# A change to a kernel

A Trainium2 kernel in Tile for eight cores. Each change is traced through the code before it is run; then its result is given, and at the end why.

## The inputs

From the reference program:

~~~python
kernel_name = 'mk_adaln_d1_jaxref_r4_c55e5d'
_drawn_inputs = setup_float32
def setup_float32(seed: int=0):
    np.random.seed(seed)
    _w = jnp.asarray
    def _L0_attn_setup():
        import jax, jax.numpy as jnp
        import numpy as np
        B, T = (4, 512)
        D_MODEL = 256
        N_HEADS = 8
        HEAD_DIM = 64
        KV_LRANK = 64
        def _orthogonalize_per_head(w):
            chunks = w.reshape(N_HEADS, HEAD_DIM, D_MODEL)
            def ns(m):
                A = m @ m.T
                Bm = 1.5 * jnp.eye(HEAD_DIM, dtype=m.dtype) - 0.5 * A
                return Bm @ m
            return jax.vmap(ns)(chunks).reshape(w.shape)
        key = jax.random.key(0)
        ks = jax.random.split(key, 6)
        def lin(k, out_dim, in_dim):
            bound = 1.0 / np.sqrt(in_dim)
            return jax.random.uniform(k, (out_dim, in_dim), jnp.float32, -bound, bound)
        Wq = _orthogonalize_per_head(lin(ks[0], N_HEADS * HEAD_DIM, D_MODEL))
        return {'x': jax.random.normal(ks[1], (B, T, D_MODEL), jnp.float32), 'Wq': Wq, 'Wkv_down': lin(ks[2], KV_LRANK, D_MODEL), 'Wk_up': lin(ks[3], N_HEADS * HEAD_DIM, KV_LRANK), 'Wv_up': lin(ks[4], N_HEADS * HEAD_DIM, KV_LRANK), 'Wo': lin(ks[5], D_MODEL, N_HEADS * HEAD_DIM)}
    _L0_attn_in = _L0_attn_setup()
    def _L0_ffn_setup():
        import jax, jax.numpy as jnp
        import numpy as np
        R = 64
        key = jax.random.key(0)
        k1, k2, k3 = jax.random.split(key, 3)
        B, S, D_IN, D_OUT = (8, 1024, 256, 256)
        x = jax.random.normal(k1, (B, S, D_IN), dtype=jnp.float32)
        weight = jax.random.normal(k2, (D_OUT, D_IN), dtype=jnp.float32) * (1.0 / np.sqrt(D_IN))
        disha = jax.random.normal(k3, (R, D_OUT), dtype=jnp.float32) * 0.01
        return {'x': x, 'weight': weight, 'disha': disha}
    _L0_ffn_in = _L0_ffn_setup()
    _L0_c = _w((lambda *s: np.random.randn(*s).astype(np.float32) * 0.05)(16, 256))
    _L0_wmod = _w((lambda *s: np.random.randn(*s).astype(np.float32) * 0.05)(256, 6 * 256) * 256 ** (-0.5))
    _d = {'L0_attn_x': _L0_attn_in['x'], 'L0_attn_Wq': _L0_attn_in['Wq'], 'L0_attn_Wkv_down': _L0_attn_in['Wkv_down'], 'L0_attn_Wk_up': _L0_attn_in['Wk_up'], 'L0_attn_Wv_up': _L0_attn_in['Wv_up'], 'L0_attn_Wo': _L0_attn_in['Wo'], 'L0_ffn_weight': _L0_ffn_in['weight'], 'L0_ffn_disha': _L0_ffn_in['disha'], 'L0_c': _L0_c, 'L0_wmod': _L0_wmod}
    _x0 = _d['L0_attn_x']
    _d['L0_attn_x'] = jax.random.normal(jax.random.fold_in(jax.random.key(0), 1), (16, 1024, 256), dtype=_x0.dtype)
    del _x0
    return _d
def setup_float32(seed=0):
    import zlib
    import numpy as np
    out = dict(_drawn_inputs(seed))
    spreads = {}
    factors = {'L0_attn_Wq': 8.0,
     'L0_attn_Wkv_down': 8.0,
     'L0_attn_Wk_up': 8.0,
     'L0_attn_Wv_up': 8.0,
     'L0_attn_Wo': 8.0,
     'L0_ffn_weight': 5.997,
     'L0_ffn_disha': 37.496}
    for name, (base, spread) in spreads.items():
        noise = np.random.default_rng([zlib.crc32(name.encode()), seed]).standard_normal(out[name].shape)
        drawn = base * np.exp(spread * noise) if base else spread * noise
        out[name] = jnp.asarray(drawn.astype(out[name].dtype))
    for name, factor in factors.items():
        out[name] = (out[name] * factor).astype(out[name].dtype)
    return out
def setup_inputs():
    return {k: jnp.asarray(v).astype(jnp.bfloat16) for k, v in setup_float32(0).items()}
~~~

## The kernel

This version passes the check below.

~~~python
import concourse.tile as tile
from concourse import bass, mybir
from concourse.libnrt import (
    PhysicalAddress,
    get_dma_mask_from_physical,
    logical_to_physical_core_id,
)
from concourse.masks import make_identity
F32 = mybir.dt.float32
F16 = mybir.dt.float16
BF = mybir.dt.bfloat16
ACT = mybir.ActivationFunctionType
ALU = mybir.AluOpType
AX = mybir.AxisListType
ENG = mybir.EngineType
N_B = 2
EPS = 1e-5
def input_shard_spec():
    eight = ("core_a", "core_b", "hbm")
    return {
        "L0_attn_x": (eight, None, None),
        "L0_c": (eight, None),
    }
def kernel(tc, ins, outs):
    nc = tc.nc
    x = ins["L0_attn_x"]
    out = outs[0]
    with (
        tc.sbuf_pool(name="const", bufs=1) as const,
        tc.sbuf_pool(name="work", bufs=2) as work,
        tc.psum_pool(name="mx", bufs=2) as mxp,
        tc.psum_pool(name="sp", bufs=1) as sp,
        tc.psum_pool(name="acc", bufs=2) as accp,
    ):
        _body(tc, nc, ins, x, out, const, work, mxp, sp, accp)
def _body(tc, nc, ins, x, out, const, work, mxp, sp, accp):
    V, S, G, T = nc.vector, nc.scalar, nc.gpsimd, nc.tensor
    def ring():
        return mxp.tile([128, 2, 512], F32, tag="mx", name="mx")
    def acc(shape, dt=F32):
        return accp.tile(shape, dt, tag="acc", name="acc")
    xs = [const.tile([128, 4, 256], BF, name=f"x_{f}") for f in range(4)]
    def load_x(f):
        b, qh = divmod(f, 2)
        nc.sync.dma_start(
            xs[f][:],
            x[b, qh * 512 : (qh + 1) * 512, :].rearrange("(p t) d -> p t d", t=4),
        )
    cT = const.tile([128, 2, N_B], BF, name="cT")
    with nc.allow_non_contiguous_dma(reason="512 values of c, transposed"):
        for b in range(N_B):
            nc.scalar.dma_start(
                cT[:, :, b], ins["L0_c"][b, :].rearrange("(k p) -> p k", p=128)
            )
    S.preload_act_table_set("natural_log_exp_and_others")
    load_x(0)
    load_x(1)
    wd = const.tile([64, 256], BF, name="wd")
    nc.sync.dma_start(wd[:], ins["L0_attn_Wkv_down"][:, :])
    wmod = const.tile([128, 2, 1536], BF, name="wmod")
    wmod_v = ins["L0_wmod"].rearrange("(k p) n -> p k n", p=128)
    nc.sync.dma_start(wmod[:, :, 0:512], wmod_v[:, :, 0:512])
    wq = const.tile([128, 4, 256], BF, name="wq")
    nc.sync.dma_start(wq[:], ins["L0_attn_Wq"].rearrange("(k p) n -> p k n", p=128))
    wk = const.tile([128, 4, 64], BF, name="wk")
    nc.sync.dma_start(wk[:], ins["L0_attn_Wk_up"].rearrange("(k p) n -> p k n", p=128))
    load_x(2)
    load_x(3)
    nc.sync.dma_start(wmod[:, :, 512:1536], wmod_v[:, :, 512:1536])
    wo = const.tile([128, 2, 512], BF, name="wo")
    nc.sync.dma_start(wo[:], ins["L0_attn_Wo"].rearrange("(k p) n -> p k n", p=128))
    wv = const.tile([128, 4, 64], BF, name="wv")
    nc.sync.dma_start(wv[:], ins["L0_attn_Wv_up"].rearrange("(k p) n -> p k n", p=128))
    wf = const.tile([128, 2, 256], BF, name="wf")
    nc.sync.dma_start(wf[:], ins["L0_ffn_weight"].rearrange("(k p) n -> p k n", p=128))
    dish = const.tile([128, 256], BF, name="dish")
    for i in range(2):
        nc.sync.dma_start(dish[i * 64 : (i + 1) * 64, :], ins["L0_ffn_disha"][:, :])
    idf = const.tile([128, 128], F32, name="idf")
    make_identity(nc, idf[:])
    id16 = const.tile([128, 128], F16, name="id16")
    G.tensor_copy(id16[:], idf[:])
    idb = const.tile([128, 128], BF, name="idb")
    G.tensor_copy(idb[:], idf[:])
    ones = const.tile([128, 128], F16, name="ones")
    G.memset(ones[:], 0.0)
    G.memset(ones[0:1, :], 16.0)
    G.memset(ones[64:65, :], 16.0)
    N_M = 3
    mrow = []
    m16 = []
    for i in range(N_M):
        t = const.tile([128, 512], F16, name=f"mrow{i}")
        G.memset(t[:], 0.0)
        mrow.append(t)
        t = const.tile([128, 32], F16, name=f"m16_{i}")
        G.memset(t[:], 0.0)
        m16.append(t)
    def stats(src, mv, k):
        st = work.tile([128, 6], F32, tag="bnst", name="bnst", bufs=4)
        V.bn_stats(st[:], src)
        V.bn_aggr(mv[:, k, :], st[:])
    def rstd_of(mv, rs, ks):
        ln = work.tile([128, 8], F32, tag="lnv", name="lnv")
        S.activation(ln[:, ks], mv[:, ks, 1], ACT.Ln, bias=eps_t[:, 0:1])
        S.activation(rs[:, ks], ln[:, ks], ACT.Exp, scale=-0.5)
    eps_t = const.tile([128, 1], F32, name="eps_t")
    V.memset(eps_t[:], EPS)
    xn = [None, None]
    lnst = {}
    def ln1_stats(b, half):
        if half == 0:
            mv = work.tile([128, 8, 2], F32, tag="mv1", name="mv1")
            rs = work.tile([128, 8], F32, tag="rs1", name="rs1")
            nb = work.tile([128, 8], F32, tag="nb1", name="nb1")
            lnst[b] = mv, rs, nb
            xn[b] = work.tile([128, 8, 256], F16, tag="xn", name="xn", bufs=1)
        mv, rs, nb = lnst[b]
        for k in range(half * 4, half * 4 + 4):
            stats(xs[b * 2 + half][:, k % 4, :], mv, k)
        ks = slice(half * 4, half * 4 + 4)
        rstd_of(mv, rs, ks)
        V.scalar_tensor_tensor(
            nb[:, ks], mv[:, ks, 0], -1.0, rs[:, ks], ALU.mult, ALU.mult
        )
    def ln1_norm(b, half, on_act):
        mv, rs, nb = lnst[b]
        for i in range(4):
            k = half * 4 + i
            src = xs[b * 2 + half][:, i, :]
            if i in on_act:
                S.activation(
                    xn[b][:, k, :], src, ACT.Identity,
                    scale=rs[:, k : k + 1], bias=nb[:, k : k + 1],
                )
            else:
                V.tensor_scalar(
                    xn[b][:, k, :], src, mv[:, k, 0:1], rs[:, k : k + 1],
                    ALU.subtract, ALU.mult,
                )
    sil = const.tile([128, 2, N_B], F32, name="sil")
    sil_b = const.tile([128, 3, 2, N_B], BF, name="sil_b")
    modT = const.tile([128, 4, 2, N_B], F32, name="modT")
    gate = const.tile([128, 2, N_B, 256], F32, name="gate")
    def silu_c():
        cf = work.tile([128, 2, N_B], F32, tag="cf", name="cf", bufs=1)
        V.tensor_copy(cf[:], cT[:])
        e = work.tile([128, 2, N_B], F32, tag="ce", name="ce", bufs=1)
        V.tensor_scalar_max(e[:], cf[:], -80.0)
        S.activation(e[:], e[:], ACT.Exp, scale=-1.0)
        V.tensor_scalar_add(e[:], e[:], 1.0)
        V.reciprocal(e[:], e[:])
        V.tensor_mul(sil[:], cf[:], e[:])
        rem = work.tile([128, 2, N_B], F32, tag="crem", name="crem", bufs=1)
        V.tensor_copy(sil_b[:, 0], sil[:])
        V.tensor_sub(rem[:], sil[:], sil_b[:, 0])
        V.tensor_copy(sil_b[:, 1], rem[:])
        V.tensor_sub(rem[:], rem[:], sil_b[:, 1])
        V.tensor_copy(sil_b[:, 2], rem[:])
        G.tensor_copy(rep[:], sil_b[:].unsqueeze(4).to_broadcast([128, 3, 2, N_B, 128]))
    rep = work.tile([128, 3, 2, N_B, 128], BF, tag="x1b", name="silrep", bufs=1)
    def modulation_T(js):
        ps = acc([128, 2, 2, N_B])
        for i, j in enumerate(js):
            blk = (0, 1, 3, 4)[j]
            for c in range(2):
                n = 0
                for k in range(2):
                    for s in range(2):
                        T.matmul(
                            ps[:, i, c, :],
                            lhsT=wmod[:, k, blk * 256 + c * 128 : blk * 256 + (c + 1) * 128],
                            rhs=sil_b[:, s, k, :],
                            start=n == 0, stop=n == 3,
                        )
                        n += 1
        for i, j in enumerate(js):
            V.tensor_scalar_add(modT[:, j], ps[:, i], float(j % 2))
    def gates(b):
        ps = acc([128, 2, 256])
        for j, blk in enumerate((2, 5)):
            n = 0
            for k in range(2):
                for s in range(3):
                    T.matmul(
                        ps[:, j, :], lhsT=rep[:, s, k, b, :],
                        rhs=wmod[:, k, blk * 256 : (blk + 1) * 256],
                        start=n == 0, stop=n == 5,
                    )
                    n += 1
        g = work.tile([128, 2, 256], F32, tag="x1T", name="graw", bufs=1)
        S.copy(g[:], ps[:])
        pos = work.tile([128, 2, 256], F32, tag="oT", name="gpos")
        neg = work.tile([128, 2, 256], F32, tag="oT", name="gneg")
        G.tensor_scalar_max(pos[:], g[:], 0.25)
        G.tensor_scalar_min(neg[:], g[:], -0.25)
        G.tensor_scalar(g[:], g[:], 0.0, None, ALU.is_ge)
        G.tensor_sub(pos[:], pos[:], neg[:])
        G.tensor_mul(pos[:], pos[:], g[:])
        G.tensor_add(gate[:, :, b, :], pos[:], neg[:])
    wdT = const.tile([128, 2, 128], F16, name="wdT")
    A = const.tile([128, 2, 4, 2, 64], F16, name="A")
    Bg = [const.tile([128, 4, 256], F16, name=f"Bg{b}") for b in range(N_B)]
    sbrow = [const.tile([128, 256], F32, name=f"sbrow{b}") for b in range(N_B)]
    avg = const.tile([128, 128], F32, name="avg")
    G.memset(avg[:], 1.0 / 256.0)
    W2g = [const.tile([128, 2, 256], F16, name=f"W2g{b}") for b in range(N_B)]
    def weights_q():
        ps = acc([128, 2, 64], BF)
        for k in range(2):
            T.transpose(ps[:, k, :], wd[:, k * 128 : (k + 1) * 128], idb[0:64, 0:64])
        for i in range(2):
            S.copy(wdT[:, :, i * 64 : (i + 1) * 64], ps[:])
        pa = ring()
        for h in range(2):
            for c in range(2):
                for p in range(4):
                    T.matmul(
                        pa[:, h, c * 256 + p * 64 : c * 256 + (p + 1) * 64],
                        lhsT=wq[h * 64 : (h + 1) * 64, p, c * 128 : (c + 1) * 128],
                        rhs=wk[h * 64 : (h + 1) * 64, p, :],
                        start=True, stop=True,
                    )
        for h in range(2):
            S.mul(
                A[:, :, :, h, :],
                pa[:, h, :].rearrange("d (c p r) -> d c p r", c=2, p=4),
                0.125,
            )
    woT = const.tile([128, 4, 256], BF, name="woT")
    W2 = const.tile([128, 2, 256], F32, name="W2")
    Bw = {}
    def w_oT(half):
        ps = acc([128, 2, 256], BF)
        for j in range(2):
            for o in range(2):
                T.transpose(
                    ps[:, j, o * 128 : (o + 1) * 128],
                    wo[:, o, (half * 2 + j) * 128 : (half * 2 + j + 1) * 128],
                    idb[:],
                )
        S.copy(woT[:, half * 2 : half * 2 + 2, :], ps[:])
    def w_2():
        ps = acc([128, 2, 256], BF)
        for c in range(2):
            for o in range(2):
                T.transpose(
                    ps[:, c, o * 128 : (o + 1) * 128],
                    wf[:, o, c * 128 : (c + 1) * 128], idb[:],
                )
        S.copy(W2[:], ps[:])
        G.tensor_tensor(
            W2[:], W2[:], dish[:].unsqueeze(1).to_broadcast([128, 2, 256]), ALU.add
        )
    def w_B(half):
        if half == 0:
            Bw[0] = const.tile([128, 4, 256], F16, name="Bw")
        pb = acc([128, 2, 256])
        for j in range(2):
            p = half * 2 + j
            for h in range(2):
                hs = slice(h * 64, (h + 1) * 64)
                T.matmul(
                    pb[hs, j, :],
                    lhsT=wv[hs, p, :], rhs=woT[hs, p, :], start=True, stop=True,
                )
        S.copy(Bw[0][:, half * 2 : half * 2 + 2, :], pb[:])
    def w_Bg(b):
        for half in range(2):
            hs = slice(half * 2, half * 2 + 2)
            G.tensor_tensor(
                Bg[b][:, hs], Bw[0][:, hs],
                gate[:, 0, b, :].unsqueeze(1).to_broadcast([128, 2, 256]), ALU.mult,
            )
    wg_ = {}
    def w_f0(b):
        wg = work.tile([128, 2, 256], F32, tag="x1h", name="wg", bufs=1)
        wg_[b] = wg
        G.tensor_tensor(
            wg[:], W2[:],
            gate[:, 1, b, :].unsqueeze(1).to_broadcast([128, 2, 256]), ALU.mult,
        )
        w16 = work.tile([128, 2, 256], F16, tag="w16", name="w16", bufs=1)
        G.tensor_copy(w16[:], wg[:])
        rep2 = work.tile([128, 2, 128], F16, tag="sbrep", name="sbrep", bufs=1)
        G.tensor_copy(rep2[:], modT[:, 2, :, b].unsqueeze(2).to_broadcast([128, 2, 128]))
        for c in range(2):
            G.tensor_scalar(
                wg[:, c, :], wg[:, c, :], modT[:, 3, c, b : b + 1], None, ALU.mult
            )
        wg_[b] = wg, w16, rep2
    def w_f1(b):
        wg, w16, rep2 = wg_[b]
        ps = acc([128, 2, 256])
        for c in range(2):
            T.matmul(
                ps[:, 0, :], lhsT=rep2[:, c, :], rhs=w16[:, c, :],
                start=c == 0, stop=c == 1,
            )
        for c in range(2):
            T.matmul(
                ps[:, 1, :], lhsT=avg[:], rhs=wg[:, c, :], start=c == 0, stop=c == 1
            )
        S.copy(sbrow[b][:], ps[:, 0, :])
        cm = work.tile([128, 256], F32, tag="cm", name="cm", bufs=1)
        S.copy(cm[:], ps[:, 1, :])
        G.tensor_tensor(
            W2g[b][:], wg[:], cm[:].unsqueeze(1).to_broadcast([128, 2, 256]), ALU.subtract
        )
    hT, latd, lat16, latn = {}, {}, {}, {}
    def prep_hT(b, half):
        if half == 0:
            hT[b] = work.tile([128, 2, 1024], F16, tag="hT", name="hT")
        ps = acc([128, 2, 512], F16)
        for c in range(2):
            for k in range(4):
                T.transpose(
                    ps[:, c, k * 128 : (k + 1) * 128],
                    xn[b][:, half * 4 + k, c * 128 : (c + 1) * 128], id16[:],
                )
        for c in range(2):
            o = hT[b][:, c, half * 512 : (half + 1) * 512]
            if c == 0:
                V.tensor_scalar(
                    o, ps[:, c], modT[:, 1, c, b : b + 1], modT[:, 0, c, b : b + 1],
                    ALU.mult, ALU.add,
                )
            else:
                S.activation(
                    o, ps[:, c], ACT.Identity,
                    scale=modT[:, 1, c, b : b + 1], bias=modT[:, 0, c, b : b + 1],
                )
    lf = {}
    def prep_lat(b, th):
        if th == 0:
            lat16[b] = work.tile([128, 1024], F16, tag="lat16", name="lat16")
            lf[b] = work.tile([128, 1024], F32, tag="x1", name="lf")
        sl = slice(th * 512, (th + 1) * 512)
        ps = acc([128, 512])
        for c in range(2):
            T.matmul(
                ps[:], lhsT=wdT[:, c, :], rhs=hT[b][:, c, sl], start=c == 0, stop=c == 1
            )
        if b == 0:
            V.tensor_scalar_mul(lat16[b][:, sl], ps[:], 1.0 / 16.0)
        else:
            S.mul(lat16[b][:, sl], ps[:], 1.0 / 16.0)
        S.copy(lf[b][:, sl], ps[:])
    def prep_diff(b):
        d = work.tile([128, 1024], F16, tag="latd", name="latd")
        latd[b] = d
        eff = work.tile([128, 128], F32, tag="eff", name="eff", bufs=1)
        for c in range(8):
            sl = slice(c * 128, (c + 1) * 128)
            if c == 0:
                G.tensor_copy(d[:, sl], lf[b][:, sl])
                G.tensor_copy(eff[:], d[:, sl])
                continue
            G.tensor_sub(d[:, sl], lf[b][:, sl], eff[:])
            if c < 7:
                G.tensor_add(eff[:], eff[:], d[:, sl])
    def prep_latn(b):
        ln = work.tile([128, 8, 65], F16, tag="latn", name="latn")
        latn[b] = ln
        ps = acc([128, 8, 64])
        for k in range(8):
            for c in range(2):
                T.matmul(
                    ps[:, k, :], lhsT=hT[b][:, c, k * 128 : (k + 1) * 128],
                    rhs=wdT[:, c, 0:64], start=c == 0, stop=c == 1,
                )
        G.memset(ln[:, :, 64:65], 1.0)
        S.copy(ln[:, :, 0:64], ps[:])
    units = [(b, qh, p) for b in range(N_B) for qh in range(2) for p in range(4)]
    NU = len(units)
    qT, mp, P, O = {}, {}, {}, {}
    On = {}
    mt = {}
    HS = (slice(0, 64), slice(64, 128))
    def q_proj(u):
        b, qh, p = units[u]
        ps = acc([128, 512])
        for c in range(2):
            T.matmul(
                ps[:], lhsT=A[:, c, p, :, :].rearrange("d h r -> d (h r)"),
                rhs=hT[b][:, c, qh * 512 : (qh + 1) * 512],
                start=c == 0, stop=c == 1,
            )
        q = work.tile([128, 512], F16, tag="qT", name="qT", bufs=8)
        S.copy(q[:], ps[:])
        qT[u] = q
    def max_mm(u, i, h):
        b, qh, p = units[u]
        t, kh = i // 2, i % 2
        if (u, i) not in mt:
            mt[(u, i)] = mxp.tile([128, 2, 512], F32, tag="mx", name="mx")
        T.matmul(
            mt[(u, i)][:, h, :], lhsT=qT[u][HS[h], t * 128 : (t + 1) * 128],
            rhs=lat16[b][HS[h], kh * 512 : (kh + 1) * 512], start=True, stop=True,
        )
    def max_red(u, i):
        t, kh = i // 2, i % 2
        if i == 0:
            mp[u] = work.tile([128, 2, 2, 4], F32, tag="mp", name="mp", bufs=3)
        V.tensor_reduce(mp[u][:, kh, :, t], mt.pop((u, i))[:], AX.X, ALU.max, negate=True)
    def max_out(u):
        m = m16[u % N_M]
        V.tensor_tensor(
            m[:].rearrange("p (t e) -> p e t", e=8)[:, 0:2],
            mp[u][:, 0], mp[u][:, 1], ALU.min,
        )
        mT = work.tile([128, 32], F16, tag="mT", name="mT", bufs=3)
        V.transpose(mT[:], m[:])
        for h in range(2):
            nc.sync.dma_start(
                mrow[u % N_M][h * 64 : h * 64 + 1, :].rearrange(
                    "o (n i) -> o n i", n=16
                ),
                mT[:].rearrange("(n e) i -> e n i", e=8)[h],
            )
    def m_add(u, h):
        T.matmul(
            sbank[h][:], lhsT=ones[HS[h], :], rhs=mrow[u % N_M][HS[h], :],
            start=True, stop=False, skip_group_check=True,
        )
    sbank = [sp.tile([128, 512], F32, name=f"sbank{h}") for h in range(2)]
    def st_mm(u, c, h):
        b, qh, p = units[u]
        hs = HS[h]
        if c == 0:
            if h == 0:
                P[u] = work.tile([128, 8, 2, 512], F16, tag="P", name="P", bufs=2)
        T.matmul(
            sbank[h][:].rearrange("k (b t i) -> k b t i", b=4, t=4),
            lhsT=latd[b][hs, c * 128 : (c + 1) * 128],
            rhs=qT[u][hs, :].rearrange("r (t b i) -> r b t i", t=4, b=4),
            start=False, stop=True, skip_group_check=True,
        )
    def st_exp(u, c, h):
        S.activation(
            P[u][:, c, h, :].rearrange("k (t b i) -> k b t i", t=4, b=4),
            sbank[h][:].rearrange("k (b t i) -> k b t i", b=4, t=4), ACT.Exp,
        )
    def p_tile(u, ks, c, h, t):
        return P[u][ks, c, h, t * 128 : (t + 1) * 128]
    def av_mm(u, half, ts):
        b, qh, p = units[u]
        if half == 0 and 0 in ts:
            O[u] = [acc([128, 4, 65]) for h in range(2)]
        for t in ts:
            for c in range(8):
                for h in (half, 1 - half):
                    ks = HS[h ^ half]
                    T.matmul(
                        O[u][h][:, t, :], lhsT=p_tile(u, ks, c, h, t),
                        rhs=latn[b][ks, c, :],
                        start=half == 0 and c == 0 and t == 0,
                        stop=half == 1 and c == 7, skip_group_check=True,
                    )
    def av_stream(u, cs):
        b, qh, p = units[u]
        if 0 in cs:
            O[u] = [acc([128, 4, 65]) for h in range(2)]
        for c in cs:
            for h in range(2):
                for t in range(4):
                    T.matmul(
                        O[u][h][:, t, :], lhsT=p_tile(u, slice(0, 128), c, h, t),
                        rhs=latn[b][:, c, :],
                        start=c == 0 and t == 0, stop=c == 7, skip_group_check=True,
                    )
    of_ = {}
    def o_copy(u, h):
        if h == 0:
            of_[u] = work.tile([128, 2, 4, 65], F32, tag="of", name="of")
        S.copy(of_[u][:, h], O[u][h][:])
    def o_norm(u):
        b, qh, p = units[u]
        if p == 0:
            On[(b, qh)] = work.tile([128, 4, 8, 64], F16, tag="On", name="On")
        rc = work.tile([128, 2, 4], F32, tag="rc", name="rc")
        V.reciprocal(rc[:], of_[u][:, :, :, 64])
        for h in range(2):
            G.tensor_tensor(
                On[(b, qh)][:, :, p * 2 + h, :], of_[u][:, h, :, 0:64],
                rc[:, h].unsqueeze(2).to_broadcast([128, 4, 64]), ALU.mult,
            )
    def o_last(u):
        b, qh, p = units[u]
        rc = work.tile([128, 2, 4], F32, tag="rc", name="rc")
        for h in range(2):
            V.reciprocal(rc[:, h], O[u][h][:, :, 64])
            V.tensor_tensor(
                On[(b, qh)][:, :, p * 2 + h, :], O[u][h][:, :, 0:64],
                rc[:, h].unsqueeze(2).to_broadcast([128, 4, 64]), ALU.mult,
            )
    outsb = {}
    gbuf = [const.tile([128, 7, 4, 256], BF, name=f"gbuf{f}") for f in range(4)]
    oT, x1, x1h, x1b, x1T, mv2, rs2 = {}, {}, {}, {}, {}, {}, {}
    def ph_tr(f, tt, on_dve=False):
        b, qh = divmod(f, 2)
        ps = acc([128, 2, 4, 128], F16)
        for j in range(2):
            for p in range(4):
                T.transpose(
                    ps[:, j, p, :],
                    On[(b, qh)][:, tt * 2 + j, p * 2 : p * 2 + 2, :].rearrange(
                        "q h r -> q (h r)"
                    ),
                    id16[:],
                )
        oT[(f, tt)] = work.tile([128, 2, 4, 128], F16, tag="oT", name="oT")
        if on_dve:
            V.tensor_copy(oT[(f, tt)][:], ps[:])
        else:
            S.copy(oT[(f, tt)][:], ps[:])
    def ph_op(f, tt):
        b, qh = divmod(f, 2)
        if tt == 0:
            x1h[f] = work.tile([128, 4, 256], F16, tag="x1h", name="x1h", bufs=1)
            x1b[f] = work.tile([128, 4, 256], F32, tag="x1b", name="x1b", bufs=1)
            mv2[f] = work.tile([128, 8, 2], F32, tag="mv2", name="mv2")
            rs2[f] = work.tile([128, 8], F32, tag="rs2", name="rs2")
        po = acc([128, 2, 256])
        for j in range(2):
            for p in range(4):
                T.matmul(
                    po[:, j, :], lhsT=oT[(f, tt)][:, j, p, :], rhs=Bg[b][:, p, :],
                    start=p == 0, stop=p == 3,
                )
        ts = slice(tt * 2, tt * 2 + 2)
        V.tensor_tensor(x1h[f][:, ts, :], po[:], xs[f][:, ts, :], ALU.add)
        for t in (tt * 2, tt * 2 + 1):
            stats(x1h[f][:, t, :], mv2[f], t)
        G.tensor_tensor(
            x1b[f][:, ts, :], x1h[f][:, ts, :],
            sbrow[b][:].unsqueeze(1).to_broadcast([128, 2, 256]), ALU.add,
        )
    def ph_rs(f, tts):
        for tt in tts:
            rstd_of(mv2[f], rs2[f], slice(tt * 2, tt * 2 + 2))
    def ph_xt(f, tts=(0, 1)):
        n = len(tts)
        ps = acc([128, 2, n * 256], F16)
        for c in range(2):
            for i in range(2 * n):
                T.transpose(
                    ps[:, c, i * 128 : (i + 1) * 128],
                    x1h[f][:, tts[0] * 2 + i, c * 128 : (c + 1) * 128], id16[:],
                )
        if f not in x1T:
            x1T[f] = work.tile([128, 2, 512], F16, tag="x1T", name="x1T", bufs=1)
        S.copy(x1T[f][:, :, tts[0] * 256 : tts[0] * 256 + n * 256], ps[:])
    def ph_ff(f, tt):
        b, qh = divmod(f, 2)
        if tt == 0:
            outsb[f] = work.tile([128, 4, 256], BF, tag="ob", name="ob", bufs=3)
        pf = acc([128, 2, 256])
        for j in range(2):
            t = tt * 2 + j
            for c in range(2):
                T.matmul(
                    pf[:, j, :], lhsT=x1T[f][:, c, t * 128 : (t + 1) * 128],
                    rhs=W2g[b][:, c, :], start=c == 0, stop=c == 1,
                )
        for j in range(2):
            t = tt * 2 + j
            V.scalar_tensor_tensor(
                outsb[f][:, t, :], pf[:, j, :], rs2[f][:, t : t + 1], x1b[f][:, t, :],
                ALU.mult, ALU.add,
            )
    pieces = [(0, 0, 4), (1, 0, 4), (2, 0, 4), (3, 0, 2), (3, 2, 2)]
    def exchange(cc, send_i, store_is):
        def logical(arm, r):
            return logical_to_physical_core_id(
                arm.logical - arm.logical % 8 + r,
                arm.node_id_4 if hasattr(arm, "node_id_4") else 0,
                trn_type="TRN2",
            )
        for arm in tc.SwitchCoreId([ENG.Pool, ENG.SP], n=128):
            me = arm.logical % 8
            if me and send_i is not None:
                f, t0, nt = pieces[send_i]
                dst = logical(arm, 0)
                pa = PhysicalAddress.from_phys(dst, node_id=arm.pa.node_id)
                cc.remote_dma(
                    gbuf[f][:, me - 1, t0 : t0 + nt], outsb[f][:, t0 : t0 + nt],
                    remote_sem=cc.sems[send_i], pid=pa.pnc, routing_id=pa.rid,
                    dma_engine_mask=get_dma_mask_from_physical(arm.pa.phys, dst),
                )
            if not me:
                if send_i == 0:
                    cc.wait_entry_barrier(synchronizes=[gbuf[0][:]])
                for i in store_is:
                    f, t0, nt = pieces[i]
                    ts = slice(t0, t0 + nt)
                    view = out.rearrange("(r b) (q p t) d -> b q p r t d", b=N_B, q=2, t=4)[
                        f // 2, f % 2
                    ]
                    total = 0
                    for k in range(1, 8):
                        mask = get_dma_mask_from_physical(logical(arm, k), arm.pa.phys)
                        total += bin(mask).count("1")
                    nc.sync.dma_start(view[:, 0, ts], outsb[f][:, ts])
                    cc.wait_inc(cc.sems[i], total, acquire=[gbuf[f][:, :, ts]])
                    if nt == 4:
                        nc.sync.dma_start(
                            view[:, 1:8].rearrange("p r t d -> p r (t d)"),
                            gbuf[f][:].rearrange("p r t d -> p r (t d)"),
                        )
                    else:
                        nc.sync.dma_start(
                            view[:, 1:8, ts].rearrange("p r t d -> p r (t d)"),
                            gbuf[f][:, :, ts].rearrange("p r t d -> p r (t d)"),
                        )
    LAG = 12
    misc = {}
    def at(g, f, *args):
        misc.setdefault(g, []).append((f, args))
    def slot(u, c):
        return LAG + 8 * u + c
    with tc.collective(
        replica_groups=[list(range(8))], shared_outs=[g[:] for g in gbuf],
        sems=len(pieces),
    ) as cc:
        silu_c()
        ln1_stats(0, 0)
        ln1_norm(0, 0, (0, 1, 2, 3))
        ln1_stats(0, 1)
        modulation_T((0, 1))
        prep_hT(0, 0)
        ln1_norm(0, 1, (3,))
        weights_q()
        prep_hT(0, 1)
        for th in range(2):
            prep_lat(0, th)
        q_proj(0)
        prep_diff(0)
        ln1_stats(1, 0)
        ln1_stats(1, 1)
        at(0, q_proj, 1)
        at(1, ln1_norm, 1, 0, (0, 1, 2, 3))
        at(1, prep_latn, 0)
        at(2, ln1_norm, 1, 1, (0, 1, 2, 3))
        at(2, q_proj, 2)
        at(3, prep_hT, 1, 0)
        at(4, prep_hT, 1, 1)
        at(5, prep_lat, 1, 0)
        at(6, prep_lat, 1, 1)
        at(6, prep_diff, 1)
        at(7, prep_latn, 1)
        for u in range(3, 8):
            at(5 + u, q_proj, u)
        at(slot(0, 3), gates, 0)
        at(slot(0, 4), w_oT, 0)
        at(slot(0, 5), w_oT, 1)
        at(slot(0, 6), w_2)
        at(slot(0, 7), gates, 1)
        at(slot(1, 4), modulation_T, (2, 3))
        at(slot(1, 5), w_B, 0)
        at(slot(1, 6), w_B, 1)
        at(slot(1, 6), w_Bg, 0)
        at(slot(1, 7), w_f0, 0)
        at(slot(2, 6), w_f1, 0)
        at(slot(2, 7), w_Bg, 1)
        at(slot(3, 2), w_f0, 1)
        at(slot(3, 6), w_f1, 1)
        for u in range(8, NU):
            at(slot(u - 4, 5), q_proj, u)
        for f in range(3):
            v = 4 * f + 4
            at(slot(v, 7), ph_tr, f, 0)
            at(slot(v + 1, 5), ph_tr, f, 1)
            at(slot(v + 1, 6), ph_op, f, 0)
            at(slot(v + 1, 7), ph_op, f, 1)
            at(slot(v + 2, 2), ph_rs, f, (0, 1))
            at(slot(v + 2, 5), ph_xt, f)
            at(slot(v + 2, 6), ph_ff, f, 0)
            at(slot(v + 2, 7), ph_ff, f, 1)
            at(slot(v + 2, 7), exchange, cc, f, ())
            at(slot(v + 3, 7), exchange, cc, None, (f,))
        with tc.manual_schedule(engines={ENG.PE, ENG.Activation}):
            for g in range(LAG + NU * 8):
                m = divmod(g, 8) if g < NU * 8 else None
                st = divmod(g - LAG, 8) if g >= LAG else None
                u, c = st or (0, 0)
                if u and c in (1, 2):
                    av_mm(u - 1, 0, (c * 2 - 2, c * 2 - 1))
                if st and c == 0:
                    m_add(u, 0)
                    if m:
                        max_mm(*m, 1)
                    st_mm(u, c, 0)
                    m_add(u, 1)
                    st_exp(u, c, 0)
                    if m:
                        max_mm(*m, 0)
                    st_mm(u, c, 1)
                else:
                    if st:
                        st_mm(u, c, 0)
                    if m:
                        max_mm(*m, 1)
                    if st:
                        st_exp(u, c, 0)
                        st_mm(u, c, 1)
                    if m:
                        max_mm(*m, 0)
                if m:
                    max_red(*m)
                    if m[1] == 0 and m[0]:
                        max_out(m[0] - 1)
                    if g == NU * 8 - 1:
                        max_out(NU - 1)
                if st:
                    st_exp(u, c, 1)
                if u and c in (3, 4):
                    av_mm(u - 1, 1, (c * 2 - 6, c * 2 - 5))
                    if c == 4:
                        o_copy(u - 1, 0)
                if u and c == 5:
                    o_copy(u - 1, 1)
                    o_norm(u - 1)
                if u == NU - 1 and c >= 5:
                    av_stream(u, ((0, 1, 2), (3, 4, 5), (6,))[c - 5])
                for f, args in misc.get(g, ()):
                    f(*args)
            av_stream(NU - 1, (7,))
            o_last(NU - 1)
            ph_tr(3, 0)
            ph_tr(3, 1, True)
            ph_op(3, 0)
            ph_op(3, 1)
            ph_xt(3, (0,))
            ph_rs(3, (0,))
            ph_ff(3, 0)
            exchange(cc, 3, ())
            ph_xt(3, (1,))
            ph_rs(3, (1,))
            ph_ff(3, 1)
        exchange(cc, 4, (3, 4))
~~~

## The check

Each version is built for the chip and then run in the instruction-level simulator with its race detector on. The run must end, and the outputs must be finite and agree with the reference within bounds. A version can fail by a data race, a semaphore race, a deadlock, NaN or inf, wrong values, a read of memory that it has not written, or a refusal by the build. The simulator fills memory that was never written with NaN and refuses most reads of bytes that still belong to an earlier tile. Tile gives a tile its slot at its first write; tiles of one tag take their slots in the order in which the code first writes them, while other ready work may be reordered; a deadlock over slots is found when the kernel is built.

## Change 1, to the kernel above

~~~diff
--- before.py
+++ after.py
@@ -512,30 +512,33 @@
         oT[(f, tt)] = work.tile([128, 2, 4, 128], F16, tag="oT", name="oT")
         if on_dve:
             V.tensor_copy(oT[(f, tt)][:], ps[:])
-        else:
-            S.copy(oT[(f, tt)][:], ps[:])
-    def ph_op(f, tt):
+            return
+        S.copy(oT[(f, tt)][:, 0], ps[:, 0])
+        after.append(lambda: S.copy(oT[(f, tt)][:, 1], ps[:, 1]))
+    after = []
+    def ph_op(f, t):
         b, qh = divmod(f, 2)
-        if tt == 0:
+        if t == 0:
             x1h[f] = work.tile([128, 4, 256], F16, tag="x1h", name="x1h", bufs=1)
             x1b[f] = work.tile([128, 4, 256], F32, tag="x1b", name="x1b", bufs=1)
             mv2[f] = work.tile([128, 8, 2], F32, tag="mv2", name="mv2")
             rs2[f] = work.tile([128, 8], F32, tag="rs2", name="rs2")
-        po = acc([128, 2, 256])
-        for j in range(2):
-            for p in range(4):
-                T.matmul(
-                    po[:, j, :], lhsT=oT[(f, tt)][:, j, p, :], rhs=Bg[b][:, p, :],
-                    start=p == 0, stop=p == 3,
-                )
-        ts = slice(tt * 2, tt * 2 + 2)
-        V.tensor_tensor(x1h[f][:, ts, :], po[:], xs[f][:, ts, :], ALU.add)
-        for t in (tt * 2, tt * 2 + 1):
-            stats(x1h[f][:, t, :], mv2[f], t)
-        G.tensor_tensor(
-            x1b[f][:, ts, :], x1h[f][:, ts, :],
-            sbrow[b][:].unsqueeze(1).to_broadcast([128, 2, 256]), ALU.add,
-        )
+        po = acc([128, 256])
+        for p in range(4):
+            T.matmul(
+                po[:], lhsT=oT[(f, t // 2)][:, t % 2, p, :], rhs=Bg[b][:, p, :],
+                start=p == 0, stop=p == 3,
+            )
+        V.tensor_tensor(x1h[f][:, t, :], po[:], xs[f][:, t, :], ALU.add)
+        G.tensor_tensor(x1b[f][:, t, :], x1h[f][:, t, :], sbrow[b][:], ALU.add)
+    def ph_st(f, ts):
+        for t in ts:
+            st = work.tile([128, 6], F32, tag="bnst", name="bnst", bufs=4)
+            V.bn_stats(st[:], x1h[f][:, t, :])
+            st_[(f, t)] = st
+        for t in ts:
+            V.bn_aggr(mv2[f][:, t, :], st_[(f, t)][:])
+    st_ = {}
     def ph_rs(f, tts):
         for tt in tts:
             rstd_of(mv2[f], rs2[f], slice(tt * 2, tt * 2 + 2))
@@ -550,7 +553,12 @@
                 )
         if f not in x1T:
             x1T[f] = work.tile([128, 2, 512], F16, tag="x1T", name="x1T", bufs=1)
-        S.copy(x1T[f][:, :, tts[0] * 256 : tts[0] * 256 + n * 256], ps[:])
+        cs = slice(tts[0] * 256, tts[0] * 256 + n * 256)
+        if n == 1:
+            S.copy(x1T[f][:, :, cs], ps[:])
+            return
+        S.copy(x1T[f][:, 0, cs], ps[:, 0])
+        after.append(lambda: S.copy(x1T[f][:, 1, cs], ps[:, 1]))
     def ph_ff(f, tt):
         b, qh = divmod(f, 2)
         if tt == 0:
@@ -570,7 +578,7 @@
                 ALU.mult, ALU.add,
             )
     pieces = [(0, 0, 4), (1, 0, 4), (2, 0, 4), (3, 0, 2), (3, 2, 2)]
-    def exchange(cc, send_i, store_is):
+    def exchange(cc, send_i, store_is, part=None):
         def logical(arm, r):
             return logical_to_physical_core_id(
                 arm.logical - arm.logical % 8 + r,
@@ -601,18 +609,16 @@
                     for k in range(1, 8):
                         mask = get_dma_mask_from_physical(logical(arm, k), arm.pa.phys)
                         total += bin(mask).count("1")
-                    nc.sync.dma_start(view[:, 0, ts], outsb[f][:, ts])
+                    if part == 0:
+                        nc.sync.dma_start(view[:, 0, ts], outsb[f][:, ts])
                     cc.wait_inc(cc.sems[i], total, acquire=[gbuf[f][:, :, ts]])
-                    if nt == 4:
-                        nc.sync.dma_start(
-                            view[:, 1:8].rearrange("p r t d -> p r (t d)"),
-                            gbuf[f][:].rearrange("p r t d -> p r (t d)"),
-                        )
-                    else:
-                        nc.sync.dma_start(
-                            view[:, 1:8, ts].rearrange("p r t d -> p r (t d)"),
-                            gbuf[f][:, :, ts].rearrange("p r t d -> p r (t d)"),
-                        )
+                    lo, hi = (0, 7) if part is None else ((0, 3), (3, 7))[part]
+                    if part is None:
+                        nc.sync.dma_start(view[:, 0, ts], outsb[f][:, ts])
+                    nc.sync.dma_start(
+                        view[:, 1 + lo : 1 + hi, ts].rearrange("p r t d -> p r (t d)"),
+                        gbuf[f][:, lo:hi, ts].rearrange("p r t d -> p r (t d)"),
+                    )
     LAG = 12
     misc = {}
     def at(g, f, *args):
@@ -666,20 +672,25 @@
         at(slot(3, 2), w_f0, 1)
         at(slot(3, 6), w_f1, 1)
         for u in range(8, NU):
-            at(slot(u - 4, 5), q_proj, u)
+            at(slot(u - 4, 0 if u < 9 else 7 if u % 4 == 1 else 0), q_proj, u)
         for f in range(3):
             v = 4 * f + 4
             at(slot(v, 7), ph_tr, f, 0)
             at(slot(v + 1, 5), ph_tr, f, 1)
             at(slot(v + 1, 6), ph_op, f, 0)
             at(slot(v + 1, 7), ph_op, f, 1)
-            at(slot(v + 2, 2), ph_rs, f, (0, 1))
-            at(slot(v + 2, 5), ph_xt, f)
-            at(slot(v + 2, 6), ph_ff, f, 0)
-            at(slot(v + 2, 7), ph_ff, f, 1)
-            at(slot(v + 2, 7), exchange, cc, f, ())
-            at(slot(v + 3, 7), exchange, cc, None, (f,))
-        with tc.manual_schedule(engines={ENG.PE, ENG.Activation}):
+            at(slot(v + 2, 0), ph_st, f, (0, 1))
+            at(slot(v + 2, 5), ph_op, f, 2)
+            at(slot(v + 2, 6), ph_op, f, 3)
+            at(slot(v + 2, 7), ph_xt, f)
+            at(slot(v + 3, 0), ph_st, f, (2, 3))
+            at(slot(v + 3, 2), ph_rs, f, (0, 1))
+            at(slot(v + 3, 5), ph_ff, f, 0)
+            at(slot(v + 3, 6), ph_ff, f, 1)
+            at(slot(v + 3, 6), exchange, cc, f, ())
+            at(slot(v + 4 + (f < 2), 0), exchange, cc, None, (f,), 0)
+            at(slot(v + 5 + (f < 2), 0) if f < 2 else slot(v + 4, 1), exchange, cc, None, (f,), 1)
+        with tc.manual_schedule(engines={ENG.PE, ENG.Activation, ENG.DVE}):
             for g in range(LAG + NU * 8):
                 m = divmod(g, 8) if g < NU * 8 else None
                 st = divmod(g - LAG, 8) if g >= LAG else None
@@ -720,17 +731,28 @@
                         o_copy(u - 1, 0)
                 if u and c == 5:
                     o_copy(u - 1, 1)
+                if u and c == 6:
                     o_norm(u - 1)
                 if u == NU - 1 and c >= 5:
                     av_stream(u, ((0, 1, 2), (3, 4, 5), (6,))[c - 5])
+                todo = after[:]
+                del after[:]
                 for f, args in misc.get(g, ()):
                     f(*args)
+                for f in todo:
+                    f()
             av_stream(NU - 1, (7,))
             o_last(NU - 1)
             ph_tr(3, 0)
             ph_tr(3, 1, True)
+            for f in after:
+                f()
             ph_op(3, 0)
             ph_op(3, 1)
+            ph_st(3, (0, 1))
+            ph_op(3, 2)
+            ph_op(3, 3)
+            ph_st(3, (2, 3))
             ph_xt(3, (0,))
             ph_rs(3, (0,))
             ph_ff(3, 0)
~~~

### Trace

1. Hunks in order.
   - `ph_tr`: the ACT copy of `oT` splits in two, and the second half is queued in `after`.
   - `ph_op`: works per token group `t`, with a 1 KiB `acc` tile, and writes `x1h` and `x1b` per `t`.
   - `ph_st`: new; `bn_stats` into tag `bnst` (bufs 4), then `bn_aggr` into `mv2`.
   - `ph_xt`: for two groups the copy splits, with the second half in `after`.
   - `exchange`: gains `part`; stores gbuf rows 0:3 or 3:7, or all 7.
   - Schedule: `q_proj` for u>=8 and the `ph_rs`, `ph_xt` and `ph_ff` calls move; stores become two calls at later slots; DVE joins the manual engines.
   - Loop: `o_norm` moves to c == 6; `after` is drained after the next trip's `misc`. The tail calls `ph_st` and drains `after`.

2. Do the deferred lambdas bind the right tiles? `ps`, `f`, `tt` and `cs` are locals of each call, and the loop's `f` belongs to `_body`, a different scope. `todo = after[:]` and `del after[:]` run before `misc`, so a copy queued at trip g runs at g+1. `after` and `st_` are assigned before any call. The binding holds.

3. Can the late copy starve `acc` (2 slots)? First trip: `ph_tr(0,0)` at slot(4,7) takes one slot. At slot(5,0) there is no `acc` allocation and the lambda frees it; `av_mm(4,0,...)` at slot(5,1) then takes both. `ph_tr(0,1)` at slot(5,5) follows `o_copy(4,1)`. `ph_op(0,0)` at slot(5,6) takes the other slot, then the lambda copies. At slot(5,7) `q_proj(9)` and `ph_op(0,1)` use slots freed by that ACT copy and by DVE adds. `ph_xt(0)` at slot(6,7) leaves one slot, which `q_proj(11)` at slot(7,0) uses; the lambda follows, before `av_mm` at c=1. Tail: two `ph_tr` tiles, both read before `ph_op(3,0)`. No slot waits on a reader placed behind its own next user.

4. Does the new `q_proj` timing reach its readers? u=8 is at slot(4,0)=44, with its maxima from g=64. u=9 is at slot(5,7)=59, needed at 72. u=13 is at slot(9,7)=91, needed at 104. u=15 is at slot(11,0)=100, needed at 120. `qT` has 8 buffers; `qT[0]` is last read at slot(0,7), well before trip 44. This closes.

5. Are the single-buffer tiles still safe? `x1h[0]` is first written at slot(5,6) and last read by statistics at slot(7,0); `x1h[1]` starts at slot(9,6). `x1b[0]` ends at slot(7,6) and `x1T[0]` likewise. For f=2, `ph_ff` ends at slot(15,6), before the tail. The `oT` pair ends with `ph_op(f,3)` at slot(v+2,6), before the next `ph_tr` at slot(v+4,7).

6. Is the normalisation complete before use? `ph_st(f,(0,1))` is at slot(v+2,0), after ops 0 and 1; `ph_st(f,(2,3))` is at slot(v+3,0), after ops 2 and 3; `ph_rs` follows at slot(v+3,2) and `ph_ff` at c=5. In the tail, all `ph_st` calls precede `ph_rs(3,...)`. `bnst` holds two live tiles of four. DVE, ACT and PE now follow one program order, in which each producer precedes its consumer; semaphores for same-engine reads remain Tile's. `o_norm` at c=6 precedes `ph_tr(f,0)` at c=7 of that unit. New operands are VectorE reads of SBUF, or one PSUM input, and GpSimd ops on SBUF only; the Trainium skill's PSUM page bars GpSimd from PSUM, and none touches it.

7. Does every store still run? `slot(u,c)` is `LAG + 8 * u + c` with LAG 12, NU 16, and the loop is `range(LAG + NU * 8)`, that is g = 0..139.
   - f=0 (v=4): send at slot(7,6)=74; stores at slot(9,0)=84 and slot(10,0)=92.
   - f=1 (v=8): send at slot(11,6)=106; stores at slot(13,0)=116 and slot(14,0)=124.
   - f=2 (v=12): send at slot(15,6)=138; `slot(v + 4 + (f < 2), 0)` is slot(16,0)=140, and `slot(v + 4, 1)` is 141.
   
   Both last values lie past g = 139. `misc` is read only by `misc.get(g, ())` inside the loop.

8. Does some other line store piece 2? The old entry at slot(15,7)=139 was removed. The only calls after the loop are `exchange(cc, 3, ())`, with nothing to store, and `exchange(cc, 4, (3, 4))`, which stores pieces (3,0,2) and (3,2,2). Thus `view` for f=2, b=1, q=0, is written by no DMA: sixteen batch rows split into eight ranks of two, so 512 rows in the odd-numbered batch of each rank stay untouched in `out`. Core 0's `outsb[2]` and the remote `gbuf[2]` contents are computed but go nowhere. The simulator fills unwritten memory with NaN, so the output is not finite there.

9. Are the halves for f=0 and 1 sound? Part 0 covers view 1:4 from gbuf 0:3, and part 1 covers view 4:8 from gbuf 3:7; row 0 is stored in part 0. Both call `cc.wait_inc(cc.sems[i], total, ...)`, while each sender sends a piece once. If that call counts a fresh `total` on each use, the second wait would never be met; if it is a threshold, it passes at once. Its body is not printed, so this remains a possible hang rather than a derived one. Pieces 3 and 4 use `part=None`, with one wait each and all eight rows stored.

10. Weighing: the lost store of piece 2 follows on every schedule from 140 and 141 against `range(140)`, and leaves NaN in an output. A hang at the second `wait_inc` would come earlier in the run, but depends on an unprinted body. The forecast is a run that ends with unwritten, non-finite output rows, the repeated wait being the chief alternative.

Verdict before the run: it produces NaN or inf (chance of passing: 3 in 100).

### Result

The version deadlocked.

~~~text
concourse.bass_interp.DeadlockException: Deadlock detected!
Tile acc_4635 (needed by I-4636, InstMatmult from kernel.py::570) is waiting for a slot of tag 'acc' (without tag= or offset=, a tile's tag is its name) of pool 'acc' (bufs=2); all of that tag's slots are held by acc_4608, acc_4609.
If the tiles on a line above must be live at the same time, raise bufs= for their tag or give some of them another tag.
Core 0, ins I-4637, InstMatmult from kernel.py::570 deadlocked waiting for instruction I-4636, InstMatmult from kernel.py::570 to start in instruction I-4637
Core 0, ins I-4638, InstMatmult from kernel.py::570 deadlocked waiting for instruction I-4637, InstMatmult from kernel.py::570 to start in instruction I-4638
Core 0, ins I-4640, InstTensorScalarPtr from kernel.py::576 deadlocked waiting for instruction I-4637, InstMatmult from kernel.py::570 to complete in instruction I-4640
Core 0, ins I-4640, InstTensorScalarPtr from kernel.py::576 deadlocked waiting for instruction I-4639, InstMatmult from kernel.py::570 to complete in instruction I-4640
Core 0, ins I-4641, InstTensorScalarPtr from kernel.py::576 deadlocked waiting for instruction I-4640, InstTensorScalarPtr from kernel.py::576 to start in instruction I-4641
Core 0, ins I-4642, InstMatmult from kernel.py::433 deadlocked waiting for instruction I-4639, InstMatmult from kernel.py::570 to start in instruction I-4642
Core 0, ins I-4643, InstActivation from kernel.py::440 deadlocked waiting for i
~~~

## Trying a fix

The build finds that `acc_4635`, for I-4636 at line 570, has no slot; `acc_4608` and `acc_4609` hold both. The change moved `ph_ff(2, 0)` to slot(15,5). There `av_stream(15, (0, 1, 2))` runs before `misc` and has taken both slots for `O[15]`, read only by `o_last` after the loop. PE order is fixed, so the later products cannot overtake I-4636. Moving only `ph_ff(2, 0)` ahead leaves `ph_ff(2, 1)` at slot(15,6) stuck likewise: both must precede the stream, which may follow `misc`. The message is cut after I-4643. Two more slips: the piece 2 stores at 140 and 141 lie outside `range(140)`, and each half announces `total` again although senders send once. A drain and one announcement per piece mend them.

~~~diff
--- before.py
+++ after.py
@@ -612,5 +612,6 @@
                     if part == 0:
                         nc.sync.dma_start(view[:, 0, ts], outsb[f][:, ts])
-                    cc.wait_inc(cc.sems[i], total, acquire=[gbuf[f][:, :, ts]])
+                    if part != 1:
+                        cc.wait_inc(cc.sems[i], total, acquire=[gbuf[f][:, :, ts]])
                     lo, hi = (0, 7) if part is None else ((0, 3), (3, 7))[part]
                     if part is None:
@@ -687,5 +688,5 @@
             at(slot(v + 3, 2), ph_rs, f, (0, 1))
             at(slot(v + 3, 5), ph_ff, f, 0)
-            at(slot(v + 3, 6), ph_ff, f, 1)
+            at(slot(v + 3, 6 if f < 2 else 5), ph_ff, f, 1)
             at(slot(v + 3, 6), exchange, cc, f, ())
             at(slot(v + 4 + (f < 2), 0), exchange, cc, None, (f,), 0)
@@ -734,6 +735,4 @@
                 if u and c == 6:
                     o_norm(u - 1)
-                if u == NU - 1 and c >= 5:
-                    av_stream(u, ((0, 1, 2), (3, 4, 5), (6,))[c - 5])
                 todo = after[:]
                 del after[:]
@@ -742,6 +741,11 @@
                 for f in todo:
                     f()
+                if u == NU - 1 and c >= 5:
+                    av_stream(u, ((0, 1, 2), (3, 4, 5), (6,))[c - 5])
             av_stream(NU - 1, (7,))
             o_last(NU - 1)
+            for g in (slot(NU, 0), slot(NU, 1)):
+                for f, args in misc.get(g, ()):
+                    f(*args)
             ph_tr(3, 0)
             ph_tr(3, 1, True)
~~~

At slot(15,5) `o_copy(14, 1)` has released `O[14]`, both `ph_ff(2, ...)` tiles fit the two slots, and their VectorE reads free them for `O[15]`. Piece 2 is now stored in two halves. The second half's read relies on the count announced in an earlier switch: a dependent after the join still waits for it. That dependence across switches is the main new risk; no buffer grows, and a pass is likely. Chance of passing: 82 in 100.

The patched version passed the check.

The run confirms that the edits together pass the check; the patched version was not run on a chip, and no edit was tested alone. The patch cures the slot cycle. It gives up the stream's place ahead of `misc` and the separate trip of `ph_ff(2, 1)`. "both must precede the stream" is too strong: both calls could also follow `o_last(NU - 1)`, before `ph_tr(3, 0)`, with the send of piece 2.

## Why change 1 failed

A tile of a full tag waits for the last use, read or write, of a tile that holds a slot, and `manual_schedule` lets no PE instruction pass the one that waits. Before the change `ph_ff(2, ...)` ran at slot(14,6) and slot(14,7), before `O[15]` existed.

In this kernel `cc.wait_inc` only declares a gain in the count. Later accesses to the acquired buffers wait for it, and the kernel's end waits for every announced count.

On a chip. The build stops while the instructions are being ordered, so no program exists and nothing reaches a chip.

The trace in hindsight. Step 3 went wrong. It traced units 4 to 7, then jumped to the tail and concluded "No slot waits on a reader placed behind its own next user." It assumed that unit 15 behaves like the others, though step 5 itself placed the last `ph_ff` for f=2 at slot(15,6).

Steps 7 and 8 were right that piece 2 loses its stores. The patched version runs them in a drain after `o_last(NU - 1)`. No run shows the NaN, because the build stops first.

Step 9 left the repeated `cc.wait_inc` open. A second call announces a total that no sender supplies. The store of part 1, which reads the acquired `gbuf[f]`, would wait for it, as would the kernel's end: likely a hang (not run), though at that store and not at the call, where step 10 places it. The patched version has `if part != 1:`. Step 10 weighed only run-time faults, because step 3 had ruled out the build-time one, and so its forecast of a run that ends was false.

To carry over. When calls that allocate tiles of one tag move under a manual engine order, check every new place, trips with special cases included: list which tiles of that tag hold its slots there, and make sure that a slot is free or that all uses of one of those tiles can finish without waiting for the moved call.
